# A change to a kernel

A Trainium2 kernel in raw Bass. Each change is traced through the code before it is run; then its result is given, and at the end why.

## The inputs

From the reference program:

~~~python
kernel_name = 'mk_cond_resid_d2_seqx_r8_51c48e'
~~~

The reference program's inputs, by name, type and shape:

~~~text
x: float32 [128, 32, 512]
itok_B_78_3631: int32 [128]
itok_B_6_15: int32 [128]
L0_cond_log_dt: float32 [32]
L0_cond_C: float32 [32, 64, 2]
L0_cond_log_A_real: float32 [32, 64]
L0_cond_A_imag: float32 [32, 64]
L0_cond_D: float32 [32]
L1_cond_base_weight: float32 [512, 512]
L1_cond_base_bias: float32 [512]
L1_cond_lora_A_w: float32 [32, 16, 512]
L1_cond_lora_B_w: float32 [32, 512, 16]
~~~

## The kernel

This version passes the check below. Parts that the changes do not touch are left out, as marked.

~~~python
import math
from contextlib import ExitStack
import concourse.bass as bass
from concourse import mybir
F32 = mybir.dt.float32
F32R = mybir.dt.float32r
I32 = mybir.dt.int32
ALU = mybir.AluOpType
ACT = mybir.ActivationFunctionType
P = 128
NB, NH, L = 128, 32, 512
NS = 64
LC = L // P
AD, R = 32, 16
NA, NC = 16, 32
NL = NA + NC
BT = P // NH
NT = NB // BT
BR = BT * R
PAD = P + L
assert NA * NC == L and 2 * NS == P and 2 * BR == P
INV_2PI = 1 / (2 * math.pi)
TWO_PI_HI = 6.28125
TWO_PI_LO = 2 * math.pi - TWO_PI_HI
TURN = 6.283185
SMALL_TURN = 6.283184
ROUND = 1.5 * 2.0 ** 23
# ... lines 28 to 30 left out
def expm1_terms(n):
    pts = [math.log(2) / 2 * math.cos((2 * i + 1) * math.pi / (2 * n)) for i in range(n)]
    div = [math.expm1(p) / p for p in pts]
    for j in range(1, n):
        for i in range(n - 1, j - 1, -1):
            div[i] = (div[i] - div[i - 1]) / (pts[i] - pts[i - j])
    poly = [div[-1]]
    for i in range(n - 2, -1, -1):
        poly = [(poly[k - 1] if k else 0.0) - (pts[i] * poly[k] if k < len(poly) else 0.0)
                for k in range(len(poly) + 1)]
        poly[0] += div[i]
    return poly
EXPM1 = expm1_terms(6)
GROUPS = ((0, 8), (8, 16), (16, 24), (24, 32))
G = 8
NG = len(GROUPS)
XS = 4
SS = 6
ZS = 4
KS = 2
XP = 2
XT = 4
TS = 2
YS = 4
BS = 4
OS = XS
AHEAD = 6
EARLY = NH - 2
EARLY_T = 2
NW = 4
PRE = 7
X_AT = {7: 8, 9: 9, 12: 10, 14: 11, 16: 12, 18: 13, 20: 14, 22: 15}
IDS_AT = 6
A_AT, B_AT, W_AT = {10: 0, 13: 1}, {15: 0, 17: 1}, {24: 0, 26: 1}
XT_AT = 30
SPLIT_A = {17: 0, 18: 1, 19: 2, 20: 3}
SPLIT_B = {22: 0, 23: 1, 24: 2, 25: 3}
SPLIT_W = {29: 0, 30: 1, 31: 2}
K_AFTER = {1: 0, 2: 7, 3: 14}
WARM = 15
STEPS_AT = {2: (4, 5, 6, 7, 8, 9), 3: (10, 11, 12, 13, 14, 15)}
QA = 2
BC = AD * R // NW
assert BC == P and G * (NA + NL) == L and NW == LC == XT and EARLY % XS == TS
def build(nc, x_conv, x_tile, params, table, d_row, length, ids_all, w_t, bias, a_t, b_rows, out):
    ctx = ExitStack()
    with ctx:
        def sb(name, shape, dt=F32):
            return ctx.enter_context(nc.sbuf_tensor(name, shape, dt))
        def pb(name, shape):
            return ctx.enter_context(nc.psum_tensor(name, shape, F32))
        def sem(name):
            return ctx.enter_context(nc.semaphore(name))
        k_pad = nc.dram_tensor("k_pad", (NH, PAD, 2), F32, kind="Internal").ap()
        b_tab = nc.dram_tensor("b_tab", (2 * AD * R, L), F32, kind="Internal").ap()
        par = sb("par", [P, 7, NH])
        tab = sb("tab", [P, NL + 3])
        dt = sb("dt", [P, NH])
        ea = sb("ea", [P, NH])
        zr = sb("zr", [P, NH])
        zi = sb("zi", [P, NH])
        th = sb("th", [P, NH])
# ... lines 93 to 104 left out
        sm = sb("sm", [P, 8, NH])
        mag = sb("mag", [P, NH, NL])
        with nc.sbuf_tensor("work", [P, BS, G * (NA + NL)], F32) as work:
            pass
# ... lines 109 to 116 left out
        row0 = sb("row0", [1, NA])
        zero = sb("zero", [2 * NH, P])
        len_sb = sb("len_sb", [P, NB], I32)
        mask = sb("mask", [P, LC, NB])
        pos = mask[:, :, :].bitcast(I32)
        strip = sb("strip", [P, SS, L, 2], F32R)
        xp = sb("xp", [P, XS, LC, 2, P], F32R)
        z_all = sb("z_all", [P, NH, LC, NB])
        w_sb = sb("w_sb", [P, LC, L])
        w_hi = sb("w_hi", [P, LC, L], F32R)
# ... lines 127 to 136 left out
        x_t = sb("x_t", [P, XT, L])
# ... lines 138 to 149 left out
        def y_bank(s):
            return (y_ps, k_ps)[s % YS // TS][:, s % TS, :]
        par_in, table_in, d_in, len_in, ids_in = (sem(n) for n in ("par_in", "table_in", "d_in", "len_in", "ids_in"))
        bias_in = sem("bias_in")
        b_in = [sem(f"b_in{n}") for n in range(2)]
        w_in = [sem(f"w_in{n}") for n in range(2)]
        a_in = [sem(f"a_in{n}") for n in range(2)]
        x_landed = [sem(f"x_landed{n}") for n in range(NH // XP)]
        strip_landed = [sem(f"strip_landed{s}") for s in range(SS)]
        xt_landed = [sem(f"xt_landed{s}") for s in range(XT)]
        b_landed = [sem(f"b_landed{s}") for s in range(BS)]
        stored = [sem(f"stored{s}") for s in range(OS)]
        tab_hi_stored, tab_lo_stored = sem("tab_hi_stored"), sem("tab_lo_stored")
        k_stored, pad_stored, strip_begun = sem("k_stored"), sem("pad_stored"), sem("strip_begun")
        pool_step, dve_step = sem("pool_step"), sem("dve_step")
        pos_ready, zeroed, eye_ready, own_ready = (sem(n) for n in ("pos_ready", "zeroed", "eye_ready", "own_ready"))
        ea_ready, zr_ready, th_ready, rc_ready, rec_ready, ez_ready = (
            sem(n) for n in ("ea_ready", "zr_ready", "th_ready", "rc_ready", "rec_ready", "ez_ready"))
        scaled, exponents, mags, turn_ready, angle_ready, cs_ready, phased = (
            sem(n) for n in ("scaled", "exponents", "mags", "turn_ready", "angle_ready", "cs_ready", "phased"))
        k_hi_put = sem("k_hi_put")
        reduced, sines_ready, factors, k_done, k_hi_done, k_lo_done = (
            sem(n) for n in ("reduced", "sines_ready", "factors", "k_done", "k_hi_done", "k_lo_done"))
        conv_done, z_masked = sem("conv_done"), sem("z_masked")
        x1_done, x1_early, xhi_early, xlo_early = (sem(n) for n in ("x1_done", "x1_early", "xhi_early", "xlo_early"))
        xc_hi_done, xc_lo_done = sem("xc_hi_done"), sem("xc_lo_done")
        w_eye, w_hi_done, w_split = sem("w_eye"), sem("w_hi_done"), sem("w_split")
        a_hi_done, a_split, ids_ready = sem("a_hi_done"), sem("a_split"), sem("ids_ready")
        gathered, act_gathered, idx_ready = (sem(n) for n in ("gathered", "act_gathered", "idx_ready"))
        xhi_done, xlo_done, tab_hi, tab_lo = sem("xhi_done"), sem("xlo_done"), sem("tab_hi"), sem("tab_lo")
        h_done, hb_done, hs_done, h2_done, hm_done, hhi_done, hlo_done = (
            sem(n) for n in ("h_done", "hb_done", "hs_done", "h2_done", "hm_done", "hhi_done", "hlo_done"))
        base_done, y_done, o_done = sem("base_done"), sem("y_done"), sem("o_done")
        def in_chunks(a):
            return a.rearrange("p (c n) -> p c n", c=LC)
        def z_rows(t, h0=0, h1=NH):
            return z_all[:, h0:h1, :, bass.ds(t * BT, BT)].rearrange("p h c b -> p c h b")
        def by_head(a, h0=0, h1=NH):
            return a.rearrange("p c (h b) -> p c h b", b=BT)[:, :, h0:h1, :]
        block = ctx.enter_context(nc.Block())
        @block.sync
        def _(sp):
            def load_pair(n):
                sp.dma_start(z_all[:, n * XP:(n + 1) * XP, :, :].rearrange("p h c b -> p h (c b)"),
                             x_conv[:, n * XP:(n + 1) * XP, :]).then_inc(x_landed[n], 16)
            def load_half(to, src, n, done):
                c = to.shape[1] // 2
                sp.dma_start(to[:, n * c:(n + 1) * c, :], src[:, n * c:(n + 1) * c, :]).then_inc(done[n], 16)
            def store_table(e, part, done):
                rows = b_tab[e * AD * R:(e + 1) * AD * R, :].rearrange("(p n) l -> p n l", n=NW)
                sp.dma_start(rows, part).then_inc(done, 16)
            sp.dma_start(par[:, :, :], params).then_inc(par_in, 16)
            sp.dma_start(tab[:, :], table).then_inc(table_in, 16)
            load_pair(0)
            load_pair(1)
            sp.dma_start(d_sb[:, :], d_row).then_inc(d_in, 16)
            sp.wait_ge(zeroed, 1)
            sp.dma_start(k_pad[:, 0:P, :].rearrange("h (o p) e -> h o (p e)", o=2),
                         zero[0:NH, :].unsqueeze(1).to_broadcast((NH, 2, P))).then_inc(pad_stored, 16)
            sp.dma_start(len_sb[:, :], length).then_inc(len_in, 16)
            for n in range(2, PRE):
                load_pair(n)
            def load_strip(h, s, j0, j1, done):
                src = bass.AP(tensor=k_pad.tensor, offset=k_pad.offset + 2 * (h * PAD + 1 + j0),
                              ap=[[2, P], [1, 2 * (j1 - j0)]])
                sp.dma_start(strip[:, s, j0:j1, :].rearrange("p l e -> p (l e)").bitcast(F32), src).then_inc(done, 16)
            def load_x_tile(t, s):
                sp.dma_start(x_t[:, s, :], x_tile[t]).then_inc(xt_landed[s], 16)
            sp.wait_ge(pad_stored, 16)
            for h in range(NH):
                for k, (h0, h1) in enumerate(GROUPS):
                    if h == h0:
                        sp.wait_ge(k_stored, 16 * (k + 1))
                if h >= SS:
                    sp.wait_ge(conv_done, h + 1 - SS)
                if h == 0:
                    load_strip(h, 0, 0, L // 2, strip_begun)
                    load_strip(h, 0, L // 2, L, strip_landed[0])
                else:
                    load_strip(h, h % SS, 0, L, strip_landed[h % SS])
                if h in X_AT:
                    load_pair(X_AT[h])
                if h == IDS_AT:
                    sp.dma_start(ids[:, :], ids_all).then_inc(ids_in, 16)
                if h in A_AT:
                    load_half(a_raw, a_t, A_AT[h], a_in)
                if h in B_AT:
                    load_half(b_raw, b_rows, B_AT[h], b_in)
                if h == XT_AT:
                    sp.wait_ge(tab_lo, NW)
                    load_x_tile(0, 0)
                if h in W_AT:
                    load_half(w_sb, w_t, W_AT[h], w_in)
            def store(t, s):
                sp.wait_ge(o_done, t + 1)
                rows_of = out.rearrange("(t b h) l -> t h b l", b=BT, h=NH)[bass.ds(t, 1), :, :, :]
                sp.dma_start(rows_of.rearrange("o h b l -> (o h) b l"), o_sb[:, s, :]).then_inc(stored[s], 16)
            def pass_tile(t, s):
                sp.wait_ge(xlo_done, t + (1 - XT))
                load_x_tile(t, s % XT)
                if not isinstance(t, int) or t >= AHEAD:
                    store(t - AHEAD, (s - AHEAD) % OS)
            load_x_tile(1, 1)
            store_table(0, b_hl[:, :, :].bitcast(F32), tab_hi_stored)
            store_table(1, b_lo, tab_lo_stored)
            sp.dma_start(bias_sb[:, :], bias.to_broadcast((P, L))).then_inc(bias_in, 16)
            load_x_tile(2, 2)
            load_x_tile(3, 3)
            for t in range(XT, 2 * OS):
                pass_tile(t, t)
            with sp.Fori(2, NT // OS) as lap:
                for s in range(OS):
                    pass_tile(lap * OS + s, s)
            for t in range(NT - AHEAD, NT - 1):
                store(t, t % OS)
            for n in range(2):
                cols = slice(n * L // 2, (n + 1) * L // 2)
                sp.wait_ge(o_done, NT + n)
                rows_of = out.rearrange("(t b h) l -> t h b l", b=BT, h=NH)[NT - 1:NT, :, :, cols]
                sp.dma_start(rows_of.rearrange("o h b l -> (o h) b l"), o_sb[:, OS - 1, cols]).then_inc(stored[OS - 1], 16)
            for s in range(OS):
                sp.wait_ge(stored[s], 16 * (NT // OS + s // (OS - 1)))
        @block.gpsimd
        def _(pool):
            steps = [0]
            def link(ins):
                steps[0] += 1
                ins.then_inc(pool_step, 1)
                pool.wait_ge(pool_step, steps[0])
            g = nc.gpsimd
            g.memset(zero[:, :], 0.0).then_inc(zeroed, 1)
            link(g.memset(row0[:, :], 0.0))
            g.memset(row0[:, 0:1], 1.0).then_inc(zeroed, 1)
            link(g.memset(eye[:, :], 0.0))
            g.affine_select(out=eye[:, :], in_=eye[:, :], compare_op=ALU.not_equal, fill=1.0,
# ... lines 285 to 288 left out
            def twice(a):
                return a.unsqueeze(1).to_broadcast((P, 2, NH))
            pool.wait_ge(par_in, 16)
            pool.wait_ge(table_in, 16)
            link(g.tensor_scalar(par[:, 3:5, :], par[:, 3:5, :], tab[:, NL:NL + 1], None, ALU.mult))
            link(g.tensor_tensor(sm[:, 1, :], ai, ai, ALU.mult))
            link(g.tensor_tensor(sm[:, 6:8, :], par[:, 4:6, :], twice(ai), ALU.mult))
# ... lines 296 to 305 left out
            link(g.tensor_scalar(th_1[:, :], th[:, :], 1.0, 1.0, ALU.mult, ALU.add))
            pool.wait_ge(turn_ready, 1)
            link(g.tensor_scalar(an[:, 0, :], turn, -0.25, None, ALU.is_lt))
            link(g.tensor_scalar(an[:, 0, :], an[:, 0, :], -0.25, None, ALU.add))
            g.tensor_tensor(cs_x[:, 0, :], an[:, 0, :], turn, ALU.add).then_inc(angle_ready, 1)
            pool.wait_ge(rec_ready, 1)
            g.tensor_tensor(ez[:, :], th_1[:, :], rr[:, 1, :], ALU.mult).then_inc(ez_ready, 1)
            link(g.tensor_tensor(mm[:, 1, 1, :], sm[:, 6, :], sm[:, 4, :], ALU.subtract))
            link(g.tensor_tensor(mm[:, 1, 0, :], sm[:, 5, :], sm[:, 7, :], ALU.add))
            four = mm[:, :, :, :].rearrange("p o t h -> p (o t) h")
            g.tensor_tensor(four, four, rr[:, 0, :].unsqueeze(1).to_broadcast((P, 4, NH)), ALU.mult).then_inc(scaled, 1)
            pool.wait_ge(scaled, 1)
            pool.wait_ge(factors, 2)
            g.iota(pos, pattern=[[P, LC], [0, NB]], base=0, channel_multiplier=1).then_inc(pos_ready, 1)
# ... lines 320 to 326 left out
            def split_w(n):
                pool.wait_ge(w_hi_done, n + 1)
                g.tensor_tensor(w_lo[:, n, :], w_sb[:, n, :], w_hi[:, n, :].bitcast(F32),
                                ALU.subtract).then_inc(w_split, 1)
# ... lines 331 to 340 left out
            def gather(t, s):
                for q in range(QA, BT):
                    i = pool.value_load(ids[0:1, t * BT + q:t * BT + q + 1], min_val=0, max_val=AD - 1)
                    src = a_hl[:, bass.ds(i, 1), :, :].bitcast(F32).rearrange("p o e (c r) -> p (o e) c r", c=LC)
                    last = g.tensor_copy(ag[:, s, :, :, q, :].rearrange("p c e r -> p e c r"), src)
                last.then_inc(gathered, 1)
            def gather_b(t):
                g.indirect_dma_start(out=b_hl[:, t % BS, :].bitcast(F32), out_offset=None, in_=b_tab,
                                     in_offset=bass.IndirectOffsetOnAxis(ap=b_idx[:, t:t + 1], axis=0)
                                     ).then_inc(b_landed[t % BS], 16)
# ... lines 351 to 353 left out
            def add_ones(c):
                pool.wait_ge(w_in[c // 2], 16)
                d = w_sb[:, c, c * P:(c + 1) * P]
                g.tensor_tensor(d, d, eye[:, :], ALU.add).then_inc(w_eye, 1)
# ... lines 358 to 368 left out
            for t in range(NT):
                if t >= TS:
                    pool.wait_ge(h_done, t + (1 - TS))
                    gather(t, t % TS)
                if t >= BS:
                    pool.wait_ge(y_done, t + (1 - BS))
                gather_b(t)
        @block.scalar
        def _(act):
            def split_w(n):
                act.wait_ge(w_eye, n + 1)
                act.activation(w_hi[:, n, :], w_sb[:, n, :], ACT.Copy).then_inc(w_hi_done, 1)
            def split_x(h):
                act.wait_ge(x_landed[h // XP], 16)
                if h >= XS:
                    act.wait_ge(conv_done, h + 1 - XS)
                act.activation(xp[:, h % XS, :, 0, :], z_all[:, h, :, :], ACT.Copy).then_inc(xc_hi_done, 1)
            def magnitudes(h0, h1, n):
                act.wait_ge(exponents, n)
                act.activation(mag[:, h0:h1, :], mag[:, h0:h1, :], ACT.Exp).then_inc(mags, 1)
            def group_sines(k):
                n = GROUPS[k][1] - GROUPS[k][0]
                act.wait_ge(reduced, k + 1)
                act.activation(sines[:, 0:n, :], xx[:, 0:n, :], ACT.Sin, scale=TURN).then_inc(sines_ready, 1)
            def group_store(k):
                (h0, h1), s = GROUPS[k], k % KS
                n = h1 - h0
                act.wait_ge(k_done, k + 1)
                if k >= KS:
                    act.wait_ge(k_stored, 16 * (k + 1 - KS))
                if k >= 1:
                    act.wait_ge(k_lo_done, k)
                act.activation(k_hi[:, 0:n, :], k_ps[0:NA, s, 0:n * NC].rearrange("a (h c) -> a h c", c=NC),
                               ACT.Copy).then_inc(k_hi_done, 1)
                act.wait_ge(k_hi_done, k + 1)
                act.activation(k_sb[:, s, 0:n, :, 0], k_hi[:, 0:n, :].bitcast(F32), ACT.Copy).then_inc(k_hi_put, 1)
                act.wait_ge(k_hi_put, k + 1)
                act.wait_ge(k_lo_done, k + 1)
                if k >= 1:
                    act.wait_ge(k_stored, 16 * k)
                act.dma_start(k_pad[h0:h1, P:PAD, :].rearrange("h (a c) e -> a h (c e)", a=NA),
                              k_sb[:, s, 0:n, :, :].rearrange("a h c e -> a h (c e)")
                              ).then_inc(k_stored, 16)
            act.wait_ge(par_in, 16)
            act.activation(ea[:, :], par[:, 0, :], ACT.Exp).then_inc(ea_ready, 1)
            act.wait_ge(zr_ready, 1)
            act.activation(th[:, :], zr[:, :], ACT.Tanh, scale=0.5).then_inc(th_ready, 1)
            act.wait_ge(table_in, 16)
            for h in range(GROUPS[0][1]):
                act.activation(mag[:, h, :], tab[:, 0:NL], ACT.Exp, scale=zr[:, h:h + 1]).then_inc(mags, 1)
            act.wait_ge(angle_ready, 1)
            act.activation(cs[:, :, :], cs_x[:, :, :], ACT.Sin, scale=SMALL_TURN).then_inc(cs_ready, 1)
            group_sines(0)
            split_x(0)
            split_x(1)
            group_store(0)
            act.dma_start(z_all[:, PRE * XP:(PRE + 1) * XP, :, :].rearrange("p h c b -> p h (c b)"),
                          x_conv[:, PRE * XP:(PRE + 1) * XP, :]).then_inc(x_landed[PRE], 16)
            group_sines(1)
            magnitudes(GROUPS[1][0], NH, 1)
            split_x(2)
            split_x(3)
            for h in range(XS, NH):
                for k, last in K_AFTER.items():
                    if h == last + XS:
                        group_store(k)
                split_x(h)
                for k, at in STEPS_AT.items():
                    if h == at[3]:
                        group_sines(k)
                if h in SPLIT_B:
                    n = SPLIT_B[h]
                    act.wait_ge(b_in[n // 2], 16)
                    act.wait_ge(factors, 2 * NG)
                    act.activation(b_hl[:, n, :], b_raw[:, n, :], ACT.Copy).then_inc(tab_hi, 1)
                if h in SPLIT_A:
                    n = SPLIT_A[h]
                    part = slice(n * AD // NW, (n + 1) * AD // NW)
                    act.wait_ge(a_in[n // 2], 16)
                    act.activation(a_hl[:, part, 0, :], a_raw[:, part, :], ACT.Copy).then_inc(a_hi_done, 1)
                if h in SPLIT_W:
                    split_w(SPLIT_W[h])
            def gather(t, s):
                for q in range(QA):
                    i = act.value_load(ids[0:1, bass.ds(t * BT + q, 1)], min_val=0, max_val=AD - 1)
                    src = a_hl[:, bass.ds(i, 1), :, :].bitcast(F32).rearrange("p o e (c r) -> p (o e) c r", c=LC)
                    for e in range(2):
                        last = act.activation(ag[:, s, :, e, q, :], src[:, e, :, :], ACT.Copy)
                last.then_inc(act_gathered, 1)
            def x1_hi(t, s, first):
                act.wait_ge(x1_done, t + 1)
                if not first:
                    act.wait_ge(base_done, t + (1 - XS))
                act.activation(xp[:, s % XS, :, 0, :], in_chunks(x_t[:, s % XT, :]), ACT.Copy).then_inc(xhi_done, 1)
            def h_down(t, b):
                act.wait_ge(h_done, t + 1)
                act.activation(h_b[:, b, :], h_ps[BR:P, b, 0:2 * P], ACT.Copy).then_inc(hb_done, 1)
            def h_rounded(t, b, first):
                act.wait_ge(hm_done, t + 1)
                if not first:
                    act.wait_ge(y_done, t + (1 - TS))
                for o in (0, BR):
                    act.activation(h_hi[o:o + BR, b, :], h_m[:, b, :], ACT.Copy).then_inc(hhi_done, 1)
            def step(i, s):
                known, b = isinstance(i, int), (s + 1) % TS
                if not known or i + 3 < NT:
                    x1_hi(i + 3, s + 3, known and i + 3 < XS)
                h_down(i + 1, b)
                if not known or i + 3 < NT:
                    gather(i + 3, b)
                h_rounded(i + 1, b, known and i + 1 < TS)
            act.wait_ge(ids_ready, 1)
            act.wait_ge(a_split, NW)
            def part_rounded(t, h0, h1, done):
                act.activation(by_head(xp[:, t, :, 0, :], h0, h1), by_head(in_chunks(x_t[:, t, :]), h0, h1),
                               ACT.Copy).then_inc(done, 1)
            split_w(NW - 1)
            gather(0, 0)
            gather(1, 1)
            for t in range(EARLY_T):
                act.wait_ge(x1_early, t + 1)
                part_rounded(t, 0, EARLY, xhi_early)
            for t in range(EARLY_T):
                act.wait_ge(x1_done, t + 1)
                part_rounded(t, EARLY, NH, xhi_done)
            x1_hi(2, 2, True)
            h_down(0, 0)
# ... lines 496 to 505 left out
        def _(dve):
            steps = [0]
            def link(ins):
                steps[0] += 1
                ins.then_inc(dve_step, 1)
                dve.wait_ge(dve_step, steps[0])
            V = nc.vector
            def exp(dst, x):
                c, k, r, q = (ex[:, n, :] for n in range(4))
                link(V.tensor_scalar(c, x, -87.3, 88.0, ALU.max, ALU.min))
                link(V.tensor_scalar(k, c, LOG2_E, ROUND, ALU.mult, ALU.add))
                link(V.tensor_scalar(k, k, -ROUND, None, ALU.add))
                link(V.scalar_tensor_tensor(r, k, -LN2_HI, c, ALU.mult, ALU.add))
                link(V.scalar_tensor_tensor(r, k, -LN2_LO, r, ALU.mult, ALU.add))
                link(V.tensor_scalar(ex_i[:, :], k, 127.0, 2.0 ** 23, ALU.add, ALU.mult))
                link(V.tensor_scalar(q, r, EXPM1[-1], None, ALU.mult))
                for term in EXPM1[-2::-1]:
                    link(V.scalar_tensor_tensor(q, q, term, r, ALU.add, ALU.mult))
                return V.scalar_tensor_tensor(dst, q, 1.0, ex_i[:, :].bitcast(F32), ALU.add, ALU.mult)
            def exponents_of(h0, h1):
                V.tensor_tensor(mag[:, h0:h1, :], zr[:, h0:h1].unsqueeze(2).to_broadcast((P, h1 - h0, NL)),
                                tab[:, 0:NL].unsqueeze(1).to_broadcast((P, h1 - h0, NL)),
                                ALU.mult).then_inc(exponents, 1)
            dve.wait_ge(par_in, 16)
            link(exp(dt[:, :], par[:, 6, :]))
            dve.wait_ge(ea_ready, 1)
            V.scalar_tensor_tensor(zr[:, :], ea[:, :], -1.0, dt[:, :], ALU.mult, ALU.mult).then_inc(zr_ready, 1)
            link(V.tensor_tensor(zi[:, :], par[:, 1, :], dt[:, :], ALU.mult))
            dve.wait_ge(zr_ready, 1)
            dve.wait_ge(table_in, 16)
            def small_angles():
                k, a = an[:, 0, :], an[:, 1, :]
                link(V.tensor_scalar(k, zi[:, :], INV_2PI, ROUND, ALU.mult, ALU.add))
                link(V.tensor_scalar(k, k, -ROUND, None, ALU.add))
                link(V.scalar_tensor_tensor(a, k, -TWO_PI_HI, zi[:, :], ALU.mult, ALU.add))
                link(V.scalar_tensor_tensor(a, k, -TWO_PI_LO, a, ALU.mult, ALU.add))
                V.tensor_scalar(cs_x[:, 1, :], a, INV_2PI, None, ALU.mult).then_inc(turn_ready, 1)
                dve.wait_ge(turn_ready, 1)
            turn = cs_x[:, 1, :]
            def coefficients():
                dve.wait_ge(cs_ready, 1)
                dve.wait_ge(ez_ready, 1)
                link(V.tensor_tensor(cs[:, :, :], cs[:, :, :], ez[:, :].unsqueeze(1).to_broadcast((P, 2, NH)), ALU.mult))
                link(V.tensor_scalar(cs[:, 0, :], cs[:, 0, :], 1.0, None, ALU.add))
                dve.wait_ge(scaled, 1)
                link(V.tensor_tensor(cs_m[:, :, :, :], cs[:, :, :].unsqueeze(1).to_broadcast((P, 2, 2, NH)), mm[:, :, :, :],
                                     ALU.mult))
                link(V.tensor_tensor(ct[:, :, :], cs_m[:, :, 0, :], cs_m[:, :, 1, :], ALU.add))
            def k_low(k):
                n, s = GROUPS[k][1] - GROUPS[k][0], k % KS
                dve.wait_ge(k_hi_done, k + 1)
                V.tensor_tensor(k_sb[:, s, 0:n, :, 1], k_ps[0:NA, s, 0:n * NC].rearrange("a (h c) -> a h c", c=NC),
                                k_hi[:, 0:n, :].bitcast(F32), ALU.subtract).then_inc(k_lo_done, 1)
            def group(k):
                (h0, h1), s = GROUPS[k], k % KS
                n = h1 - h0
                u, v, x = uu[:, 0:n, :], vv[:, 0:n, :], xx[:, 0:n, :]
                lag = tab[:, 0:NL].unsqueeze(1).to_broadcast((P, n, NL))
                def wide(a, m):
                    return a[:, h0:h1].unsqueeze(2).to_broadcast((P, n, m))
                def turns():
                    link(V.tensor_tensor(u[:, :, NA:NA + NL], wide(turn, NL), lag, ALU.mult))
                def phases():
                    c = u[:, :, 2 * NA:NA + NL]
                    V.tensor_scalar(u[:, :, 0:NA], u[:, :, NA:2 * NA], -0.25, None, ALU.add).then_inc(phased, 1)
                    V.tensor_scalar(c, c, tab[:, NL + 1:NL + 2], None, ALU.add).then_inc(phased, 1)
                    dve.wait_ge(phased, 2 * (k + 1))
                def whole():
                    link(V.tensor_scalar(v, u, ROUND, -ROUND, ALU.add, ALU.add))
                def fraction():
                    if k:
                        dve.wait_ge(sines_ready, k)
                    V.tensor_tensor(x, u, v, ALU.subtract).then_inc(reduced, 1)
                def multiply():
                    dve.wait_ge(sines_ready, k + 1)
                    if k >= KS:
                        dve.wait_ge(k_done, k + 1 - KS)
                    both = ct[:, :, h0:h1].rearrange("p o h -> p h o").unsqueeze(3).to_broadcast((P, n, 2, NA))
                    link(V.tensor_tensor(g2[:, 0:n, :, :], sines[:, 0:n, 0:2 * NA].rearrange("p h (o a) -> p h o a", o=2),
                                         both, ALU.mult))
                    link(V.tensor_tensor(gg[:, s, 0:n, :], g2[:, 0:n, 0, :], g2[:, 0:n, 1, :], ALU.add))
                def scale():
                    dve.wait_ge(mags, GROUPS[0][1] + min(k, 1))
                    V.tensor_tensor(gg[:, s, 0:n, :], gg[:, s, 0:n, :], mag[:, h0:h1, 0:NA], ALU.mult).then_inc(factors, 1)
                    V.tensor_tensor(ee[:, s, 0:n, :], sines[:, 0:n, 2 * NA:NA + NL], mag[:, h0:h1, NA:NL],
                                    ALU.mult).then_inc(factors, 1)
                return [turns, phases, whole, fraction, multiply, scale]
            def adapter_ids():
                dve.wait_ge(ids_in, 16)
                row_c = tab[:, NL + 2:NL + 3]
                link(V.tensor_copy(id_f[:, 1, :], ids[:, :]))
                link(V.tensor_scalar(id_f[:, 0, :], id_f[:, 1, :], 0.0, float(AD), ALU.is_lt, ALU.mult))
                link(V.tensor_tensor(id_f[:, 1, :], id_f[:, 1, :], id_f[:, 0, :], ALU.add))
                link(V.tensor_scalar(id_f[:, 0, :], id_f[:, 1, :], 0.0, float(AD - 1), ALU.max, ALU.min))
                V.tensor_copy(ids[:, :], id_f[:, 0, :]).then_inc(ids_ready, 1)
                dve.wait_ge(ids_ready, 1)
                V.tensor_scalar(b_idx[:, :], ids[:, NB:NB + NT], float(R), row_c, ALU.mult,
                                ALU.add).then_inc(idx_ready, 1)
            def masks():
                dve.wait_ge(pos_ready, 1)
                dve.wait_ge(len_in, 16)
                link(V.tensor_tensor(mask[:, :, :], pos,
                                     len_sb[:, :].unsqueeze(1).to_broadcast((P, LC, NB)), ALU.is_lt))
            def remainder(h):
                dve.wait_ge(xc_hi_done, h + 1)
                V.tensor_tensor(xp[:, h % XS, :, 1, :], z_all[:, h, :, :], xp[:, h % XS, :, 0, :].bitcast(F32),
                                ALU.subtract).then_inc(xc_lo_done, 1)
            def head(h, b0=0, b1=NB):
                dve.wait_ge(conv_done, h + 1)
                V.tensor_tensor(z_all[:, h, :, b0:b1], in_chunks(z_ps[:, h % ZS, :])[:, :, b0:b1], mask[:, :, b0:b1],
                                ALU.mult).then_inc(z_masked, 1)
            small_angles()
            turns, phases, whole, fraction, multiply, scale = group(0)
            turns()
            phases()
            dve.wait_ge(rc_ready, 1)
            V.reciprocal(rr[:, :, :], rc[:, :, :]).then_inc(rec_ready, 1)
            whole()
            fraction()
            coefficients()
            multiply()
            scale()
            turns, phases, whole, fraction, multiply, scale = group(1)
            turns()
            phases()
            whole()
            k_low(0)
            fraction()
            exponents_of(GROUPS[1][0], NH)
            remainder(0)
            remainder(1)
            multiply()
            scale()
            remainder(2)
            remainder(3)
            masks()
            beside = {h: do for k, at in STEPS_AT.items() for h, do in zip(at, group(k))}
            for h in range(XS, NH):
                head(h - XS)
                for k, last in K_AFTER.items():
                    if h == last + XS:
                        k_low(k)
                remainder(h)
                if h in beside:
                    beside[h]()
                if h == 20:
                    adapter_ids()
            def x1_of(t, s, lap):
                dve.wait_ge(xt_landed[s % XT], 16 * (lap + 1))
                xt = by_head(in_chunks(x_t[:, s % XT, :]))
                V.tensor_tensor(xt, xt, z_rows(t), ALU.add).then_inc(x1_done, 1)
            def x1_remainder(t, s):
                dve.wait_ge(xhi_done, t + 1)
                V.tensor_tensor(xp[:, s % XS, :, 1, :], in_chunks(x_t[:, s % XT, :]),
                                xp[:, s % XS, :, 0, :].bitcast(F32), ALU.subtract).then_inc(xlo_done, 1)
            def h_masked(t, b):
                dve.wait_ge(hb_done, t + 1)
                V.tensor_tensor(h_s[:, b, :], h_ps[0:BR, b, 0:2 * P], h_b[:, b, :], ALU.add).then_inc(hs_done, 1)
                dve.wait_ge(hs_done, t + 1)
                V.tensor_tensor(h_s[:, b, 0:P], h_s[:, b, 0:P], h_s[:, b, P:2 * P], ALU.add).then_inc(h2_done, 1)
                dve.wait_ge(h2_done, t + 1)
                V.tensor_tensor(h_m[:, b, :], h_s[:, b, 0:P], own[:, :, :].rearrange("p h b -> p (h b)"),
                                ALU.mult).then_inc(hm_done, 1)
            def h_remainder(t, b):
                dve.wait_ge(hhi_done, 2 * t + 2)
                V.tensor_tensor(h_lo[0:BR, b, :], h_m[:, b, :], h_hi[0:BR, b, :].bitcast(F32),
                                ALU.subtract).then_inc(hlo_done, 1)
            def step(i, s, lap):
                known = isinstance(i, int)
                def there(t):
                    return not known or 0 <= t < NT
# ... lines 677 to 696 left out
                if there(i + 1) and not (known and i == NT - 2):
                    h_masked(i + 1, (s + 1) % TS)
                if there(i + 3):
                    x1_remainder(i + 3, s + 3)
                if there(i + 1):
                    h_remainder(i + 1, (s + 1) % TS)
            def part_of_x1(t, h0, h1, done):
                xt = by_head(in_chunks(x_t[:, t, :]), h0, h1)
                V.tensor_tensor(xt, xt, z_rows(t, h0, h1), ALU.add).then_inc(done, 1)
            def part_of_remainder(t, h0, h1, done):
                V.tensor_tensor(by_head(xp[:, t, :, 1, :], h0, h1), by_head(in_chunks(x_t[:, t, :]), h0, h1),
                                by_head(xp[:, t, :, 0, :].bitcast(F32), h0, h1), ALU.subtract).then_inc(done, 1)
            for h in range(NH - XS, EARLY):
                head(h)
            dve.wait_ge(z_masked, EARLY)
            dve.wait_ge(xt_landed[0], 16)
            part_of_x1(0, 0, EARLY, x1_early)
            head(NH - 2)
            dve.wait_ge(xt_landed[1], 16)
            part_of_x1(1, 0, EARLY, x1_early)
            for t in range(EARLY_T):
                dve.wait_ge(xhi_early, t + 1)
                part_of_remainder(t, 0, EARLY, xlo_early)
            head(NH - 1, 0, EARLY_T * BT)
            dve.wait_ge(z_masked, NH)
            for t in range(EARLY_T):
                part_of_x1(t, EARLY, NH, x1_done)
            for t in range(EARLY_T):
                dve.wait_ge(xhi_done, t + 1)
                part_of_remainder(t, EARLY, NH, xlo_done)
            head(NH - 1, EARLY_T * BT, NB)
            dve.wait_ge(own_ready, 1)
            dve.wait_ge(z_masked, NH + 1)
            x1_of(2, 2, 0)
            x1_remainder(2, 2)
            h_masked(0, 0)
            x1_of(3, 3, 0)
            h_remainder(0, 0)
            for i in range(OS + 1):
                step(i, i % OS, i // OS)
            with dve.Fori(1, NT // OS - 2) as lap:
                for s in range(1, OS + 1):
                    step(lap * OS + s, s, lap)
            for i in range(NT - 2 * OS + 1, NT + 1):
                step(i, i % OS, i // OS)
        @block.tensor
        def _(pe):
            def keep_warm(n):
                for _ in range(n):
                    nc.tensor.matmul(y_ps[:, 0, :], xp[:, 0, 0, 0, :], xp[:, 0, :, 0, :], start=True, stop=True)
            def group(k):
                (h0, h1), s = GROUPS[k], k % KS
                pe.wait_ge(factors, 2 * (k + 1))
                if k >= KS:
                    pe.wait_ge(k_lo_done, k + 1 - KS)
                for i in range(h1 - h0):
                    nc.tensor.matmul(k_ps[0:NA, s, i * NC:(i + 1) * NC], gg[:, s, i, :], ee[:, s, i, :],
                                     start=(i == 0), stop=False)
                nc.tensor.matmul(k_ps[0:NA, s, 0:(h1 - h0) * NC:NC], row0[:, :], d_sb[:, h0:h1],
                                 start=False, stop=True).then_inc(k_done, 1)
            def head(h):
                if h == 0:
                    pe.wait_ge(strip_begun, 16)
                else:
                    pe.wait_ge(strip_landed[h % SS], 16 * (h // SS + 1))
                pe.wait_ge(xc_lo_done, h + 1)
                if h >= ZS:
                    pe.wait_ge(z_masked, h + 1 - ZS)
                terms = [(m, t, e) for m in range(LC) for t, e in ((0, 0), (0, 1), (1, 0))]
                for n, (m, t, e) in enumerate(terms):
                    if h == 0 and (m, t, e) == (LC // 2, 0, 0):
                        pe.wait_ge(strip_landed[0], 16)
                    last = nc.tensor.matmul(z_ps[:, h % ZS, m * P:L], strip[:, h % SS, m * P:(m + 1) * P, t],
                                            xp[:, h % XS, 0:LC - m, e, :], start=(n == 0), stop=(n == len(terms) - 1))
                last.then_inc(conv_done, 1)
            pe.wait_ge(d_in, 16)
            pe.wait_ge(zeroed, 2)
            group(0)
            pe.wait_ge(xc_hi_done, 1)
            keep_warm(WARM)
            for h in range(NH):
                head(h)
                for k, last in K_AFTER.items():
                    if h == last:
                        group(k)
            def tile_h(t, s, first):
                pe.wait_ge(gathered, t + 1)
                pe.wait_ge(act_gathered, t + 1)
                pe.wait_ge(xlo_done, t + 1)
                if first:
                    pe.wait_ge(xlo_early, t + 1)
                else:
                    pe.wait_ge(hs_done, t + (1 - TS))
                for c in range(LC):
                    last = nc.tensor.matmul(h_ps[:, s % TS, 0:2 * P],
                                            ag[:, s % TS, c, :, :, :].rearrange("p e b r -> p (e b r)"),
                                            xp[:, s % XS, c, :, :].rearrange("p e n -> p (e n)"),
                                            start=(c == 0), stop=(c == LC - 1))
                last.then_inc(h_done, 1)
            def tile_base(t, s, first):
                if not first:
                    pe.wait_ge(o_done, t + (1 - YS))
                terms = [(c, e, w) for c in range(LC) for e, w in ((0, w_hi), (0, w_lo), (1, w_hi))]
                for n, (c, e, w) in enumerate(terms):
                    last = nc.tensor.matmul(y_bank(s), xp[:, s % XS, c, e, :], w[:, c, :],
                                            start=(n == 0), stop=False)
                last.then_inc(base_done, 1)
            def first_tile():
                pe.wait_ge(xhi_early, 1)
                pe.wait_ge(xhi_done, 1)
                for c in range(LC):
                    pe.wait_ge(w_hi_done, c + 1)
                    nc.tensor.matmul(y_bank(0), xp[:, 0, c, 0, :], w_hi[:, c, :], start=(c == 0), stop=False)
                pe.wait_ge(xlo_early, 1)
                pe.wait_ge(xlo_done, 1)
                for c in range(LC):
                    nc.tensor.matmul(y_bank(0), xp[:, 0, c, 1, :], w_hi[:, c, :], start=False, stop=False)
# ... lines 814 to 818 left out
            def tile_b(t, s, lap):
                b = s % TS
                pe.wait_ge(b_landed[s % BS], 16 * (lap + 1))
                pe.wait_ge(hlo_done, t + 1)
                nc.tensor.matmul(y_bank(s), h_hi[:, b, :], b_hl[:, s % BS, :], start=False, stop=False)
                nc.tensor.matmul(y_bank(s), h_lo[:, b, :], b_hl[:, s % BS, :],
                                 start=False, stop=True).then_inc(y_done, 1)
            pe.wait_ge(z_masked, EARLY)
            first_tile()
            for t in range(OS):
# ... lines 829 to 837 left out
            def last_half(n):
                y = y_bank(YS - 1 + n)[:, 0:L // 2]
                cols = slice(n * L // 2, (n + 1) * L // 2)
                pe.wait_ge(o_done, NT - YS + n)
                terms = [(c, e, w) for c in range(LC) for e, w in ((0, w_hi), (0, w_lo), (1, w_hi))]
                for k, (c, e, w) in enumerate(terms):
                    nc.tensor.matmul(y, xp[:, (NT - 1) % XS, c, e, :], w[:, c, cols], start=(k == 0), stop=False)
            def last_b(n):
                y, b = y_bank(YS - 1 + n)[:, 0:L // 2], (NT - 1) % TS
                cols = slice(n * L // 2, (n + 1) * L // 2)
                pe.wait_ge(b_landed[BS - 1], 16 * (NT // BS))
                pe.wait_ge(hlo_done, NT)
                nc.tensor.matmul(y, h_hi[:, b, :], b_hl[:, BS - 1, cols], start=False, stop=False)
                nc.tensor.matmul(y, h_lo[:, b, :], b_hl[:, BS - 1, cols], start=False, stop=True).then_inc(y_done, 1)
# ... lines 852 to 862 left out
def kernel(**inputs):
# ... lines 864 to 867 left out
    def both(a):
        return np.concatenate([a.T, a.T], axis=0)
# ... lines 870 to 872 left out
    params = np.stack([both(g["L0_cond_log_A_real"]), both(g["L0_cond_A_imag"]), c_0, c_1, c_1, c_0,
                       np.broadcast_to(g["L0_cond_log_dt"][None, :], (P, NH))], axis=1)
    table = np.zeros((P, NL + 3), np.float32)
    table[:, 0:NL] = np.concatenate([NC * np.arange(NA), np.arange(NC)])
    table[:, NL] = np.repeat((1.0, -1.0), NS)
    table[:, NL + 1] = np.repeat((-0.25, 0.0), NS)
    table[:, NL + 2] = AD * R * (np.arange(P) // BR) + np.arange(P) % R
    ids = g["itok_B_6_15"]
    arrays = {
        "x_conv": g["x"].reshape(NB, NH, LC, P)[..., ::-1].transpose(3, 1, 2, 0).reshape(P, NH, L),
        "x_tile": g["x"].reshape(NT, BT, NH, LC, P).transpose(0, 4, 3, 2, 1).reshape(NT, P, L),
        "params": params,
        "table": table,
        "d_row": g["L0_cond_D"].reshape(1, NH),
        "length": np.broadcast_to(g["itok_B_78_3631"].reshape(1, NB), (P, NB)),
        "ids_all": np.concatenate([np.broadcast_to(ids, (P, NB)), np.broadcast_to(
            ids.reshape(1, NT, BT, 1), (2, NT, BT, R)).transpose(0, 2, 3, 1).reshape(P, NT)], axis=1),
# ... lines 890 to 896 left out
    args = [nc.dram_tensor(k, a.shape, mybir.dt.from_np(a.dtype), kind="ExternalInput").ap()
            for k, a in arrays.items()]
    args.append(nc.dram_tensor("out", (NB * NH, L), F32, kind="ExternalOutput").ap())
# ... lines 900 to 903 left out
~~~

## The check

Each version is built for the chip and then run in the instruction-level simulator with its race detector on. The run must end, and the outputs must be finite and agree with the reference within bounds. A version can fail by a data race, a semaphore race, a deadlock, NaN or inf, wrong values, a read of memory that it has not written, or a refusal by the build. The simulator fills memory that was never written with NaN and refuses most reads of bytes that still belong to an earlier tile.

## Change 1, to the kernel above

~~~diff
--- before.py
+++ after.py
@@ -58,16 +58,17 @@
 EARLY = NH - 2
 EARLY_T = 2
 NW = 4
-PRE = 7
-X_AT = {7: 8, 9: 9, 12: 10, 14: 11, 16: 12, 18: 13, 20: 14, 22: 15}
-IDS_AT = 6
-A_AT, B_AT, W_AT = {10: 0, 13: 1}, {15: 0, 17: 1}, {24: 0, 26: 1}
+PRE = 8
+X_AT = {7: 8, 10: 9, 13: 10, 15: 11, 18: 12, 20: 13, 22: 14, 24: 15}
+IDS_AT = 5
+A_AT, B_AT, W_AT = {9: 0, 12: 1}, {17: 0, 19: 1}, {24: 0, 26: 1}
 XT_AT = 30
 SPLIT_A = {17: 0, 18: 1, 19: 2, 20: 3}
-SPLIT_B = {22: 0, 23: 1, 24: 2, 25: 3}
+SPLIT_B = {23: 0, 24: 1, 25: 2, 26: 3}
 SPLIT_W = {29: 0, 30: 1, 31: 2}
-K_AFTER = {1: 0, 2: 7, 3: 14}
-WARM = 15
+K_AFTER = {2: 7, 3: 14}
+WARM_0, WARM_1 = 15, 2
+MAGS_AT = {4: (24, 28), 5: (28, 32)}
 STEPS_AT = {2: (4, 5, 6, 7, 8, 9), 3: (10, 11, 12, 13, 14, 15)}
 QA = 2
 BC = AD * R // NW
@@ -165,8 +166,8 @@
         pos_ready, zeroed, eye_ready, own_ready = (sem(n) for n in ("pos_ready", "zeroed", "eye_ready", "own_ready"))
         ea_ready, zr_ready, th_ready, rc_ready, rec_ready, ez_ready = (
             sem(n) for n in ("ea_ready", "zr_ready", "th_ready", "rc_ready", "rec_ready", "ez_ready"))
-        scaled, exponents, mags, turn_ready, angle_ready, cs_ready, phased = (
-            sem(n) for n in ("scaled", "exponents", "mags", "turn_ready", "angle_ready", "cs_ready", "phased"))
+        scaled, mags, turn_ready, angle_ready, cs_ready, phased = (
+            sem(n) for n in ("scaled", "mags", "turn_ready", "angle_ready", "cs_ready", "phased"))
         k_hi_put = sem("k_hi_put")
         reduced, sines_ready, factors, k_done, k_hi_done, k_lo_done = (
             sem(n) for n in ("reduced", "sines_ready", "factors", "k_done", "k_hi_done", "k_lo_done"))
@@ -203,10 +204,6 @@
             load_pair(0)
             load_pair(1)
             sp.dma_start(d_sb[:, :], d_row).then_inc(d_in, 16)
-            sp.wait_ge(zeroed, 1)
-            sp.dma_start(k_pad[:, 0:P, :].rearrange("h (o p) e -> h o (p e)", o=2),
-                         zero[0:NH, :].unsqueeze(1).to_broadcast((NH, 2, P))).then_inc(pad_stored, 16)
-            sp.dma_start(len_sb[:, :], length).then_inc(len_in, 16)
             for n in range(2, PRE):
                 load_pair(n)
             def load_strip(h, s, j0, j1, done):
@@ -383,9 +380,6 @@
                 if h >= XS:
                     act.wait_ge(conv_done, h + 1 - XS)
                 act.activation(xp[:, h % XS, :, 0, :], z_all[:, h, :, :], ACT.Copy).then_inc(xc_hi_done, 1)
-            def magnitudes(h0, h1, n):
-                act.wait_ge(exponents, n)
-                act.activation(mag[:, h0:h1, :], mag[:, h0:h1, :], ACT.Exp).then_inc(mags, 1)
             def group_sines(k):
                 n = GROUPS[k][1] - GROUPS[k][0]
                 act.wait_ge(reduced, k + 1)
@@ -409,24 +403,31 @@
                 act.dma_start(k_pad[h0:h1, P:PAD, :].rearrange("h (a c) e -> a h (c e)", a=NA),
                               k_sb[:, s, 0:n, :, :].rearrange("a h c e -> a h (c e)")
                               ).then_inc(k_stored, 16)
+            act.wait_ge(zeroed, 1)
+            act.dma_start(k_pad[:, 0:P, :].rearrange("h (o p) e -> h o (p e)", o=2),
+                          zero[0:NH, :].unsqueeze(1).to_broadcast((NH, 2, P))).then_inc(pad_stored, 16)
+            act.dma_start(len_sb[:, :], length).then_inc(len_in, 16)
             act.wait_ge(par_in, 16)
             act.activation(ea[:, :], par[:, 0, :], ACT.Exp).then_inc(ea_ready, 1)
             act.wait_ge(zr_ready, 1)
             act.activation(th[:, :], zr[:, :], ACT.Tanh, scale=0.5).then_inc(th_ready, 1)
             act.wait_ge(table_in, 16)
-            for h in range(GROUPS[0][1]):
-                act.activation(mag[:, h, :], tab[:, 0:NL], ACT.Exp, scale=zr[:, h:h + 1]).then_inc(mags, 1)
+            def magnitudes(h0, h1):
+                for h in range(h0, h1):
+                    act.activation(mag[:, h, :], tab[:, 0:NL], ACT.Exp, scale=zr[:, h:h + 1]).then_inc(mags, 1)
+            magnitudes(*GROUPS[0])
             act.wait_ge(angle_ready, 1)
             act.activation(cs[:, :, :], cs_x[:, :, :], ACT.Sin, scale=SMALL_TURN).then_inc(cs_ready, 1)
             group_sines(0)
             split_x(0)
+            magnitudes(*GROUPS[1])
+            group_store(0)
+            group_sines(1)
             split_x(1)
-            group_store(0)
-            act.dma_start(z_all[:, PRE * XP:(PRE + 1) * XP, :, :].rearrange("p h c b -> p h (c b)"),
-                          x_conv[:, PRE * XP:(PRE + 1) * XP, :]).then_inc(x_landed[PRE], 16)
-            group_sines(1)
-            magnitudes(GROUPS[1][0], NH, 1)
+            magnitudes(16, 18)
+            group_store(1)
             split_x(2)
+            magnitudes(18, 24)
             split_x(3)
             for h in range(XS, NH):
                 for k, last in K_AFTER.items():
@@ -436,6 +437,8 @@
                 for k, at in STEPS_AT.items():
                     if h == at[3]:
                         group_sines(k)
+                if h in MAGS_AT:
+                    magnitudes(*MAGS_AT[h])
                 if h in SPLIT_B:
                     n = SPLIT_B[h]
                     act.wait_ge(b_in[n // 2], 16)
@@ -522,10 +525,6 @@
                 for term in EXPM1[-2::-1]:
                     link(V.scalar_tensor_tensor(q, q, term, r, ALU.add, ALU.mult))
                 return V.scalar_tensor_tensor(dst, q, 1.0, ex_i[:, :].bitcast(F32), ALU.add, ALU.mult)
-            def exponents_of(h0, h1):
-                V.tensor_tensor(mag[:, h0:h1, :], zr[:, h0:h1].unsqueeze(2).to_broadcast((P, h1 - h0, NL)),
-                                tab[:, 0:NL].unsqueeze(1).to_broadcast((P, h1 - h0, NL)),
-                                ALU.mult).then_inc(exponents, 1)
             dve.wait_ge(par_in, 16)
             link(exp(dt[:, :], par[:, 6, :]))
             dve.wait_ge(ea_ready, 1)
@@ -585,7 +584,7 @@
                                          both, ALU.mult))
                     link(V.tensor_tensor(gg[:, s, 0:n, :], g2[:, 0:n, 0, :], g2[:, 0:n, 1, :], ALU.add))
                 def scale():
-                    dve.wait_ge(mags, GROUPS[0][1] + min(k, 1))
+                    dve.wait_ge(mags, h1)
                     V.tensor_tensor(gg[:, s, 0:n, :], gg[:, s, 0:n, :], mag[:, h0:h1, 0:NA], ALU.mult).then_inc(factors, 1)
                     V.tensor_tensor(ee[:, s, 0:n, :], sines[:, 0:n, 2 * NA:NA + NL], mag[:, h0:h1, NA:NL],
                                     ALU.mult).then_inc(factors, 1)
@@ -631,14 +630,14 @@
             whole()
             k_low(0)
             fraction()
-            exponents_of(GROUPS[1][0], NH)
             remainder(0)
-            remainder(1)
             multiply()
             scale()
+            remainder(1)
+            k_low(1)
+            masks()
             remainder(2)
             remainder(3)
-            masks()
             beside = {h: do for k, at in STEPS_AT.items() for h, do in zip(at, group(k))}
             for h in range(XS, NH):
                 head(h - XS)
@@ -711,19 +710,21 @@
             dve.wait_ge(z_masked, EARLY)
             dve.wait_ge(xt_landed[0], 16)
             part_of_x1(0, 0, EARLY, x1_early)
-            head(NH - 2)
             dve.wait_ge(xt_landed[1], 16)
             part_of_x1(1, 0, EARLY, x1_early)
-            for t in range(EARLY_T):
-                dve.wait_ge(xhi_early, t + 1)
-                part_of_remainder(t, 0, EARLY, xlo_early)
+            head(NH - 2)
+            dve.wait_ge(xhi_early, 1)
+            part_of_remainder(0, 0, EARLY, xlo_early)
             head(NH - 1, 0, EARLY_T * BT)
             dve.wait_ge(z_masked, NH)
             for t in range(EARLY_T):
                 part_of_x1(t, EARLY, NH, x1_done)
-            for t in range(EARLY_T):
-                dve.wait_ge(xhi_done, t + 1)
-                part_of_remainder(t, EARLY, NH, xlo_done)
+            dve.wait_ge(xhi_done, 1)
+            part_of_remainder(0, EARLY, NH, xlo_done)
+            dve.wait_ge(xhi_early, 2)
+            part_of_remainder(1, 0, EARLY, xlo_early)
+            dve.wait_ge(xhi_done, 2)
+            part_of_remainder(1, EARLY, NH, xlo_done)
             head(NH - 1, EARLY_T * BT, NB)
             dve.wait_ge(own_ready, 1)
             dve.wait_ge(z_masked, NH + 1)
@@ -773,7 +774,9 @@
             pe.wait_ge(zeroed, 2)
             group(0)
             pe.wait_ge(xc_hi_done, 1)
-            keep_warm(WARM)
+            keep_warm(WARM_0)
+            group(1)
+            keep_warm(WARM_1)
             for h in range(NH):
                 head(h)
                 for k, last in K_AFTER.items():
~~~

### Trace

1. Hunks in order.
   - Constants: `PRE` 8, new `X_AT`, `IDS_AT`, `A_AT`, `B_AT`, `SPLIT_B`. Group 1 leaves `K_AFTER`. `WARM_0`, `WARM_1` and `MAGS_AT` appear.
   - Semaphores: `exponents` is dropped.
   - SP: the `k_pad` zero DMA and the `len_sb` DMA leave.
   - ACT: the old `magnitudes` goes. The two DMAs arrive at the head, on `pad_stored` and `len_in`. `mag` is written per head, the `PRE` pair DMA goes, and `group_store(1)` moves before the loop. `MAGS_AT` enters the loop.
   - DVE: `exponents_of` goes, `scale` waits `mags, h1`, `k_low(1)` and `masks()` move before `remainder(2)`, and the tail on `x_t`/`xp` is reordered.
   - PE: `group(1)` and two more warm matmuls run before `head(0)`.

2. Input pairs. SP loads pairs 0 to 7, and `X_AT` names 8 to 15, so each of the 16 `x_landed` semaphores gets one DMA. Late case: pair 13 (heads 26, 27) is issued at SP h = 20, which waits `conv_done` 15. Pair 15 (heads 30, 31) goes at h = 24 after `conv_done` 19. Neither count depends on those heads, so no cycle forms.

3. Other loads. A goes at 9 and 12 for ACT h = 17 to 20. B goes at 17 and 19 (counts 12 and 14) for ACT h = 23 to 26. Each has its own semaphore with 16 awaited. `ids` now goes at h = 5, before any `conv_done` wait, and its first printed reader is `adapter_ids` at DVE h = 20, behind `ids_in`. The declarations of `ids`, `a_raw` and `b_raw` are among the left-out lines, so any alias is not visible.

4. Can the later `SPLIT_B` stall `XT_AT`? SP h = 30 waits `tab_lo` NW after issuing strip 30. The last `tab_hi` comes from ACT h = 26, needing `conv_done` 23, and strips through 30 are already issued. The instruction producing `tab_lo` is unseen, but its printed input does not need strip 31.

5. Moved DMAs. ACT runs `act.wait_ge(zeroed, 1)`, and Pool's memset of `zero` gives that count. SP still waits `pad_stored` 16 before any strip. `masks()` waits `len_in` 16 and `pos_ready`. The iota behind `pos_ready` waits `scaled` and `factors` 2, both from before DVE's group 1. ACT is a legal issuer of plain DMAs. The removed SP wait on `zeroed` guarded only the zero DMA, while `len_sb` is written by its own DMA alone.

6. Magnitudes. ACT calls cover 0-8, 8-16, 16-18, 18-24, 24-28 and 28-32: 32 increments in head order on one engine. `scale` waits 8, 16, 24, 32. For k = 1, 16 is reached before `group_store(0)`. For k = 2, scale runs at DVE h = 9, and 24 is reached before ACT's loop. For k = 3, scale runs at h = 15, and 32 is reached at ACT h = 5. `zr` and `tab` were awaited by `zr_ready` and `table_in` before the first call. Concurrent DVE reads of `mag` use other heads. No printed reader relies on the removed in-place exponent product.

7. Does the new prologue deadlock?
   - ACT: sines(0), split 0, mags to 16, store(0), sines(1), split 1, mags to 18, store(1), split 2.
   - DVE: scale(0), turns/phases/whole(1), `k_low(0)`, `fraction` (`reduced` 2), remainder 0, multiply(1), scale(1), remainder 1, `k_low(1)`, masks, remainder 2.
   - Store(0) needs `k_done` 1 from PE's `group(0)`, then `k_lo_done` 1. `k_low(0)` waits `k_hi_done` 1, which precedes ACT's wait for `k_lo_done`.
   - sines(1) needs `reduced` 2, which DVE gives without later ACT work. multiply(1) then gets `sines_ready` 2.
   - PE `group(1)` needs `factors` 4 from scale(1), whose needs are `xc_hi_done` 1, `sines_ready` 2 and `mags` 16, all before store(1).
   - Store(1) needs `k_done` 2, gives `k_hi_done` 2, and DVE reaches `k_low(1)` once split 1 has given `xc_hi_done` 2. The chain ends.

8. Store buffers. `k_hi` is rewritten in store(1) after `k_lo_done` 1 and its own `k_hi_put` 1. `k_sb` slot 1 is fresh. The DMA on shared `k_stored` follows `act.wait_ge(k_stored, 16 * k)` = 16, so two stores never share the semaphore in flight, which is the hazard the Trainium skill describes under why a DMA increments by 16. SP h = 8 waits 32, h = 16 waits 48, h = 24 waits 64.

9. PSUM. `group(1)` writes `k_ps` slot 1 while ACT and DVE read slot 0. If each slot is a bank, as `y_bank`'s 512 columns imply, the banks differ. Within slot 0, ACT's read completes at `k_hi_done` before DVE reads. Group 2 rewrites slot 0 after `k_lo_done` 1 and group 3 rewrites slot 1 after 2. The warm matmuls write `y_ps` slot 0 from `xp[:, 0, ..., 0, :]`, ready at `xc_hi_done` 1. ACT's `split_x(4)` rewrites it after `conv_done` 1, later in PE order, and matmuls complete in program order.

10. Loop for groups 2 and 3. Fraction(2) at DVE h = 7 meets sines(2) at ACT h = 7. PE `group(2)` after head 7 needs `factors` 6 from DVE h = 9, which needs `conv_done` 6. Group 3 after head 14 gets `factors` 8 from DVE h = 15, which needs `conv_done` 12. ACT stores at h = 11 and 18 meet `k_low` at the same h.

11. DVE tail. Heads through 29 give `z_masked` 30. `part_of_x1(1, 0, EARLY)` reads only heads 0 to 29, so running before `head(30)` is sound. `xt_landed[1]` comes from a load after SP's loop, whose last `conv_done` count is 26. PE heads 30 and 31 need `z_masked` 27 and 28, so waiting for the tile cannot block them. After head 30 and the first part of head 31, `z_masked` is 32 as awaited.

12. ACT's tile 1 rounding may start sooner. It writes `xp` slot 1, last read by PE head 29. `x1_early` 2 follows `z_masked` 30, hence `conv_done` 30, so that read is over.

13. A wait moved: `xhi_early` 2 no longer precedes late x1 of tile 1. ACT may be reading `x_t[:, 1]` heads 0-29 while DVE writes heads 30-31. Per 128-column chunk these are columns 0-119 and 120-127, with no shared byte. Interleaved disjoint accesses of this kind also occur between `first_tile`'s printed e = 0 reads and DVE's e = 1 writes. `part_of_remainder(1, 0, EARLY)` then has its own `xhi_early` 2 wait, and the late part waits `xhi_done` 2.

14. Consumers of the tail. `xlo_done` 1 follows both remainders of tile 0, and `xlo_done` 2 both of tile 1. Thus `tile_h` sees complete operands, and SP's reloads of `x_t` slots 0 and 1 at t = 4, 5 come after every reader. ACT's order early 0, early 1, late 0, late 1 needs `x1_early` 2 and `x1_done` 2, both given before DVE waits `xhi_done` 1.

15. PSUM at the tail: `h_ps` placement is not printed. Heads 30 and first-part 31 still precede `xlo_done` 1, and the second part of 31 still follows `xlo_done` 2, so nothing weakens there.

16. Weighing. No fault was followed to a failure. The riskiest new access is late x1 on `x_t[:, 1]` beside ACT's early rounding, closed by the disjoint `by_head` ranges 0:EARLY and EARLY:NH. The riskiest new ordering, `group(1)` before `head(0)`, closes through `magnitudes(*GROUPS[1])` and `group_sines(1)` preceding `group_store(1)`. The residue is aliasing in unseen declarations. The version is expected to pass.

Verdict before the run: it passes the check (chance of passing: 88 in 100).

### Result

The version passed the check. It also gave the right result on a Trainium2 chip.

## Why change 1 passed

A near version failed with a data race:

~~~text
RaceCondition: Single-core race (core 0)
WRITE(x_t) without proper synchronization with prior op READ(x_t) which is DVE instruction #144, but this WRITE is only synchronized with DVE instructions through #143. The current op is SDMA packets on HWDGE queue of SP (qSPDynamicHW) engines 0,1,2,3,4,5,6,7,8,9,10,11,12,13,14,15 (#67 on engine 0).
Prior Instruction I-2767 : DVE TensorTensor wait:S[xhi_early]>=2 out=[dt.float32r@xp_set+1152:[[4096, 128], [256, 4], [1, 120]]] in=[dt.float32@x_t_set+512:[[2048, 128], [128, 4], [1, 120]], dt.float32@xp_set+1024:[[4096, 128], [256, 4], [1, 120]]] op=AluOpType.subtract  update:S[xlo_early]++1
[cut]
~~~

From that version to this one:

~~~diff
--- before.py
+++ after.py
@@ -720,9 +720,10 @@
             for t in range(EARLY_T):
                 part_of_x1(t, EARLY, NH, x1_done)
-            for t in range(EARLY_T):
-                dve.wait_ge(xhi_done, t + 1)
-                part_of_remainder(t, EARLY, NH, xlo_done)
+            dve.wait_ge(xhi_done, 1)
+            part_of_remainder(0, EARLY, NH, xlo_done)
             dve.wait_ge(xhi_early, 2)
             part_of_remainder(1, 0, EARLY, xlo_early)
+            dve.wait_ge(xhi_done, 2)
+            part_of_remainder(1, EARLY, NH, xlo_done)
             head(NH - 1, EARLY_T * BT, NB)
             dve.wait_ge(own_ready, 1)
~~~

The easiest break was the reload of `x_t` slot 1. SP's `pass_tile(t, s)` waits `xlo_done, t + (1 - XT)`, so for t = 5 it waits for 2 and then overwrites slot 1. That one count must stand for every reader of tile 1, although its early remainder increments `xlo_early`, not `xlo_done`.

Here `part_of_remainder(1, 0, EARLY, xlo_early)` comes before `part_of_remainder(1, EARLY, NH, xlo_done)`, the increment to 2, on the same Vector queue, so the count covers both. The kernel before the change was protected likewise: both early remainders preceded the late loop.

The near version ran the late loop first. `xlo_done` reached 2 while the early remainder of tile 1 was still to come. The message names that reader: the subtract with `wait:S[xhi_early]>=2`, reading `x_t_set+512` (slot 1) in runs of 120, DVE instruction #144, while the SP write was ordered only through #143. The write's own line is cut; it is likely `load_x_tile(5, 1)`, the first load gated by `xlo_done` 2. The rule comes from the code and the message: a count on one semaphore covers only reads ahead of the increment that reaches it.

The prologue with `group(1)` before `head(0)` also closes, since `magnitudes(*GROUPS[1])` and `group_sines(1)` precede `group_store(1)`.

The trace in hindsight. The forecast was right. Step 14 decided it: `xlo_done` 2 follows both remainders of tile 1, so SP's reload at t = 5 comes after every reader. That is the ordering the near version lacked, though step 16 ranked the late x1 write of step 13 as the riskiest access instead. One remark in step 9 is false, without effect on the forecast: PE's `group(1)` does not write slot 1 of `k_ps` while ACT and DVE read slot 0, because it waits for `factors` 4 from `scale(1)`, which follows `k_low(0)` on the DVE queue, and `k_low(0)` waits for ACT's read through `k_hi_done` 1. Steps 3, 4, 9 and 15 rested partly on left-out lines: possible aliases of `ids`, `a_raw` and `b_raw`, the producer of `tab_lo`, the shape of `k_ps`, and the placement of `h_ps`. The checker run met no fault from any of these, and the chip run gave the right result.

To carry over. When a remainder or other read that signals one semaphore is moved past an increment of another, check whether a buffer reload waits only for that other count. The read must stay ahead of the increment that releases its slot.
